# A change to a kernel

A Trainium2 kernel in Tile. Each change is traced through the code before it is run; then its result is given, and at the end why.

## The inputs

From the reference program:

~~~python
kernel_name = 'mk_gps_d1_gnn_r8_cf39e1'
~~~

The reference program's inputs, by name, type and shape:

~~~text
x: float32 [12500, 256]
src: int32 [200000]
dst: int32 [200000]
edge_weight: float32 [200000]
L0_gnn_W: float32 [256, 256]
L0_gnn_b: float32 [256]
L0_mix_Wqkv: float32 [1536, 256]
L0_mix_Wout: float32 [256, 512]
L0_mix_bout: float32 [256]
L0_ffn_gate_w: float32 [256, 8]
L0_ffn_gate_b: float32 [8]
L0_ffn_w1: float32 [8, 256, 1024]
L0_ffn_b1: float32 [8, 1024]
L0_ffn_w2: float32 [8, 1024, 256]
L0_ffn_b2: float32 [8, 256]
~~~

## The kernel

This version passes the check below. Parts that the changes do not touch are left out, as marked.

~~~python
from contextlib import ExitStack
import concourse.bass as bass
import concourse.tile as tile
from concourse import mybir
from concourse.bass import ds
from concourse._compat import with_exitstack
F32 = mybir.dt.float32
F32R = mybir.dt.float32r
BF = mybir.dt.bfloat16
I32 = mybir.dt.int32
AF = mybir.ActivationFunctionType
OP = mybir.AluOpType
# ... lines 13 to 16 left out
N, D, NE = 12500, 256, 200000
H, DH = 8, 64
E, F, CAP = 8, 1024, 1954
# ... lines 20 to 39 left out
RW = D + 4
# ... lines 41 to 44 left out
W = 4
# ... lines 46 to 48 left out
BIG = 1.0e6
FMAX = 3.4028234663852886e38
MAGIC = 12582912.0
@with_exitstack
def gps_layer(ctx: ExitStack, tc: tile.TileContext, x, src, dst, ew, gW, gb, Wqkv, Wout, bout,
              gate_w, gate_b, w1, b1, w2, b2, out):
    nc = tc.nc
    V, S, G, T, SY = nc.vector, nc.scalar, nc.gpsimd, nc.tensor, nc.sync
# ... lines 57 to 61 left out
    b1_d = dram.tile([E, 128, F // 128], F32, name="b1_d")
# ... lines 63 to 68 left out
    dif = cst.tile([128, 128], I32, name="dif")
    G.iota(dif, pattern=[[1, 128]], base=0, channel_multiplier=-1)
    ident = cst.tile([128, 128], F32, name="ident")
    V.tensor_scalar(ident, dif, 0.0, None, op0=OP.is_equal)
# ... lines 73 to 75 left out
    V.tensor_scalar(lows, dif, 0.0, None, op0=OP.is_gt)
    V.scalar_tensor_tensor(lows, identb, HOT, lows, op0=OP.mult, op1=OP.add)
    lowi = cst.tile([128, 128], BF, name="lowi")
    V.tensor_scalar(lowi, dif, 0.0, None, op0=OP.is_ge)
# ... lines 80 to 85 left out
    ut_i = cst.tile([128, CT, CT + 1], I32, name="ut_i")
    G.iota(ut_i, pattern=[[-1, CT], [1, CT + 1]], base=0, channel_multiplier=0)
    U = cst.tile([128, CT, CT + 1], BF, name="U")
    V.tensor_scalar(U, ut_i, 0.0, None, op0=OP.is_gt)
# ... lines 90 to 100 left out
    V.scalar_tensor_tensor(bhl, brow[:, 0], first, brow[:, 1], op0=OP.mult, op1=OP.add)
# ... lines 102 to 107 left out
    def split(hi, lo, v):
        S.activation(hi, v, AF.Copy)
        V.tensor_tensor(lo, v, hi, op=OP.subtract)
    def half(lo, h, l, v):
        if lo:
            V.tensor_tensor(l, v, h, op=OP.subtract)
        else:
            S.activation(h, v, AF.Copy)
    HL = ((0, 0), (0, 1), (1, 0))
    def mul3(p, lhs, rhs, first=True, last=True):
        for i, (h, k) in enumerate(HL):
            for c in range(2):
                T.matmul(p, lhs(h, c), rhs(k, c), start=(first and i == 0 and c == 0), stop=(last and i == 2 and c == 1))
    Mw = cst.tile([128, 2, 2, D], F32R, name="Mw")
    ga = ctx.enter_context(tc.tile_pool(name="ga", bufs=2))
    zr = ga.tile([128, 512], F32, name="zr", bufs=1)
    G.memset(zr, 0.0)
    def zero_fill(v):
        v = v.rearrange("a b -> (a b)").rearrange("(p q) -> p q", p=128)
        per = v.shape[1]
        for q in range(0, per, 512):
            n = min(per, q + 512) - q
            SY.dma_start(v[:, q:q + n], zr[:, :n])
            yield
# ... lines 132 to 138 left out
    with tc.tile_pool(name="ep0", bufs=1) as ep0:
        si = ep0.tile([EB, EC], I32, name="si")
        di = ep0.tile([EB, EC], I32, name="di")
# ... lines 142 to 146 left out
        V.tensor_scalar(sb, sf, 1.0 / B, -(B - 1) / (2 * B), op0=OP.mult, op1=OP.add)
        V.tensor_scalar(sb, sb, MAGIC, None, op0=OP.add)
        V.tensor_scalar(sb, sb, MAGIC, None, op0=OP.subtract)
        V.tensor_copy(sbh, sb)
        V.scalar_tensor_tensor(sf, sb, -float(B), sf, op0=OP.mult, op1=OP.add)
        V.tensor_copy(key, di)
        V.scalar_tensor_tensor(key, key, 128.0, sf, op0=OP.mult, op1=OP.add)
# ... lines 154 to 167 left out
    b1r = wp.tile([E * F // 128, 128], F32, name="b1r")
# ... lines 169 to 175 left out
    def sort_one(c):
# ... lines 177 to 179 left out
        V.tensor_tensor(d["O"], io4[:EB, None, :NS].to_broadcast([EB, 4, NS, 4]), wide(sbh[:, cs], NS),
                        op=OP.is_equal)
    def sort_hot(c):
        d = C[c]
        d["pf"] = sps.tile([NS, CT + 1], F32, name="pq")
        for t in range(CT):
            T.matmul(d["pf"], d["O"][:, t // 4, :, t % 4], U[:EB, t, :], start=(t == 0), stop=(t == CT - 1))
        d["oi"] = so.tile([NS, 1], I32, name="oi", bufs=6)
        of = so.tile([NS, 1], F32, name="of")
        V.tensor_scalar(of, cnt[:, 0:1], float(LCAP), 2.0, op0=OP.min, op1=OP.mult)
# ... lines 190 to 199 left out
    def sort_count(c, g):
        d = C[c]
        pc = d["pc", g] = sps.tile([EB, 4, NS], F32, name="pc")
        T.matmul(pc, lows[:EB, :EB], d["O"][:, g].rearrange("p s t -> p t s"), start=True, stop=False)
        for t in range(4):
            T.matmul(pc[:, t, :], d["cc"][:, 4 * g + t:4 * g + t + 1].to_broadcast([NS, EB]),
# ... lines 206 to 225 left out
    def sort_hit(c):
        d = C[c]
        d["R"] = so.tile([EB, 4, RC, 4], BF, name="R")
        V.tensor_tensor(d["R"], io4[:EB, None, :RC].to_broadcast([EB, 4, RC, 4]), wide(d["rk"], RC), op=OP.is_equal)
        d["Rm"] = so.tile([EB, 4, 4, RC, 2], F32, name="Rm")
    def sort_value(c, k):
        d = C[c]
        cs = slice(c * CT, (c + 1) * CT)
        V.tensor_tensor(d["Rm"][:, :, :, :, k], d["R"].rearrange("p g r t -> p g t r"),
                        (key, wv)[k][:, cs].rearrange("p (g t) -> p g t", t=4)[:, :, :, None].to_broadcast([EB, 4, 4, RC]),
                        op=OP.mult)
# ... lines 237 to 242 left out
    def sort_place(c, u):
# ... lines 244 to 246 left out
        for t in range(4 * u, 4 * u + 4):
            T.matmul(d["pm"], d["Of"][:, u, t % 4, :], d["Rm"][:, u, t % 4], start=(t == 0), stop=(t == CT - 1))
# ... lines 249 to 266 left out
    def sort_gen():
        for i in range(NCH + 3):
            for s, st in enumerate(STEPS):
# ... lines 270 to 272 left out
                yield (i - 2 if s >= 2 else i - 3), COST[s]
    sg = sort_gen()
    with tc.tile_pool(name="zp", bufs=2) as zp:
# ... lines 276 to 296 left out
        def ln_norm(g):
# ... lines 298 to 300 left out
            V.scalar_tensor_tensor(r[:, 1, :nb], mv.pop(g)[:, :nb, 0], -1.0, r[:, 0, :nb], op0=OP.mult, op1=OP.mult)
# ... lines 302 to 306 left out
        def ln_gen():
            ln_load(0)
            ln_load(4)
            for g in range(0, NT + 4, 4):
                if g < NT:
                    ln_stats(g)
                yield
# ... lines 314 to 317 left out
                yield
# ... lines 319 to 326 left out
        for k, _ in sg:
# ... lines 328 to 330 left out
            while lns < 58 * sdone0 / (8 * CH[1]):
# ... lines 332 to 335 left out
    at = wcst.enter_context(tc.tile_pool(name="at", bufs=2, side="right"))
# ... lines 337 to 365 left out
    def parts(k, q):
# ... lines 367 to 369 left out
        ki = ga.tile([128, GB, tb], I32, name="ki", padded_shape=[128, GB, max(TB[2] - TB[1], TB[3] - TB[2])])
        V.tensor_copy(ki[:, :ng], mt[:, :ng, :, 0])
        ds_ = ml[k, "dst", q] = ga.tile([128, GB, tb], I32, name="dsti", padded_shape=[128, GB, max(TB[2] - TB[1], TB[3] - TB[2])])
# ... lines 373 to 376 left out
    def fetch(k, i):
        b, t = divmod(i, TB[k + 1] - TB[k])
        q, j = divmod(b, GB)
# ... lines 380 to 383 left out
    def select(k, i):
        b, t = divmod(i, TB[k + 1] - TB[k])
        q, j = divmod(b, GB)
        sel[i] = ga.tile([128, B], F32, name="s1", bufs=7)
        V.tensor_scalar(sel[i], iof[:, :B], ml[k, "sl", q][:, j, t:t + 1], ml[k, "mt", q][:, j, t, 1:2],
                        op0=OP.is_equal, op1=OP.mult)
# ... lines 390 to 409 left out
    def gather(k, beside):
# ... lines 411 to 419 left out
        for i in range(nt):
            q, r = divmod(i, GB * tb)
# ... lines 422 to 430 left out
            p, t = divmod(i, 2 * tb)
# ... lines 432 to 435 left out
            T.matmul(acc[p][:, t // tb], sel.pop(i), gt.pop(i), start=(t % tb == 0), stop=(t % tb == tb - 1))
# ... lines 437 to 442 left out
    def attn_gen():
# ... lines 444 to 448 left out
        for a in range(8):
            p = aps.tile([128, 2, 128], F32, name="kvp")
            for c in range(2):
                T.matmul(p[:, c, :], wkv[:, a, c * 128:(c + 1) * 128], cent, start=True, stop=True)
            split(WkvT[:, 0, :, a * 128:(a + 1) * 128], WkvT[:, 1, :, a * 128:(a + 1) * 128], p)
            yield (440, 400, 400)
        for a in range(2):
            p = aps.tile([128, 2, 128], F32, name="kvp")
            for c in range(2):
                T.transpose(p[:, c, :], wg[:, a, c * 128:(c + 1) * 128], ident)
            split(WgT[:, 0, :, a * 128:(a + 1) * 128], WgT[:, 1, :, a * 128:(a + 1) * 128], p)
            yield (250, 400, 400)
        for a in range(4):
            p = aps.tile([128, 2, 128], F32, name="kvp")
            for c in range(2):
                T.transpose(p[:, c, :], wo[:, c, a * 128:(a + 1) * 128], ident)
            S.activation(WoT[:, a, :], p.rearrange("p a b -> p (a b)"), AF.Copy)
            yield (250, 0, 400)
        pb = aps.tile([128, 2, 128], F32, name="kvp")
        T.transpose(pb[:, 0, :64], b1r, ident[:64, :64])
        b1t = wp.tile([128, E, F // 128], F32, name="b1t")
# ... lines 470 to 474 left out
        yield (150, 300, 500)
        dots = aps.tile([128, 4, 128], F32, name="dots")
        xa, xt, sq, kv, ss = {}, {}, {}, {}, {}
        def load(b):
            xa[b] = at.tile([R, D], F32, name="xa", bufs=4)
            SY.dma_start(xa[b], xn_d[b * R:(b + 1) * R])
        def turn(b):
            p = px[b] = aps.tile([128, 2, R], F32, name="kvp") if "x" not in px else px["x"].tile(
                [128, 2, R], F32, name="py" if b % 2 else "pl")
            a = xa.pop(b)
            for c in range(2):
                T.transpose(p[:, c, :], a[:, c * 128:(c + 1) * 128], ident)
# ... lines 487 to 491 left out
        def project(b, u):
# ... lines 493 to 496 left out
            mul3(p, lambda h, c: xt[b][:, h, c, :], lambda h, c: WkvT[:, h, c, u * 512:(u + 1) * 512])
            S.activation(sq[b][:, u * 8:u * 8 + 8, :].rearrange("p a b -> p (a b)"), p, AF.Square)
            S.activation(kv[b][:, u], p, AF.Copy)
        def var(b):
            ss[b] = at.tile([R, 16], F32, name="ss")
            V.tensor_reduce(ss[b], sq.pop(b), axis=AX.X, op=OP.add)
            V.tensor_scalar(ss[b], ss[b], 1.0 / DH, EPS, op0=OP.mult, op1=OP.add)
            V.tensor_tensor(ss[b][:, :8], ss[b][:, :8], ss[b][:, 8:], op=OP.mult)
            S.activation(ss[b][:, :8], ss[b][:, :8], AF.Sqrt)
        def scale(b):
# ... lines 507 to 509 left out
            V.tensor_tensor(v, v, s[:, :8, None].to_broadcast([R, 8, DH]), op=OP.mult)
        def dot(b, hh):
            for h in hh:
                hs = slice(h * 128, h * 128 + 128)
                T.matmul(dots[:, h, :], kv[b][:, 0, hs], kv[b][:, 1, hs], start=(b == 0 and h == 0),
# ... lines 515 to 517 left out
        load(0)
        load(1)
        for i in range(NT + 3):
            if i + 2 < NT:
                load(i + 2)
            if is_tile(i):
                turn(i)
                yield (250, 0, 300)
# ... lines 526 to 529 left out
            yield (1330, 340, 1050)
# ... lines 531 to 534 left out
            yield (440, 1300, 100)
            if is_tile(i - 1):
                project(i - 1, 1)
            yield (1330, 0, 1050)
# ... lines 539 to 542 left out
            yield (440, 650, 0)
# ... lines 544 to 549 left out
        yield (0, 0, 0)
        for h in range(4):
            p = aps.tile([128, D], F32, name="kvp")
            T.matmul(p, db[:, h, :], Wq[:, h, :], start=True, stop=True)
            S.activation(Tt[:, h, :], p, AF.Copy)
            yield (440, 0, 0)
        for c in range(2):
            p = aps.tile([128, D], F32, name="kvp")
            for h in range(4):
                T.matmul(p, Tt[:, h, c * 128:(c + 1) * 128], WoT[:, h, :], start=(h == 0), stop=(h == 3))
            split(Mw[:, 0, c, :], Mw[:, 1, c, :], p)
            yield (1750, 300, 300)
# ... lines 562 to 565 left out
    def beside_sort(k, i, n):
        if i % 3 == 0:
            next(zrg, None)
        w0, w1 = left[k], left[k + 1]
        while sdone[0] < w0 + (w1 - w0) * (i + 1) / n:
            sdone[0] += 1
            spend(next(sg, (0, (0, 0, 0)))[1])
        while not ag.done and fits((1, 1, 1)):
# ... lines 574 to 581 left out
    V.tensor_scalar(ov[:, 0:1], cnt[:, 1:2], float(RC), None, op0=OP.is_gt)
    V.tensor_scalar(ov[:, 1:2], cnt[:, 0:1], float(LCAP), None, op0=OP.is_gt)
    po = sps.tile([2, NS], F32, name="pq")
    T.matmul(po, ov, ident[:NS, :NS], start=True, stop=True)
    o1 = so.tile([2, 1], F32, name="o1")
    V.tensor_reduce(o1, po, axis=AX.X, op=OP.max)
    po2 = sps.tile([1, 2], F32, name="pq")
    T.matmul(po2, o1, ident[:2, :2], start=True, stop=True)
    o2 = so.tile([1, 1], F32, name="o2")
    V.tensor_reduce(o2, po2, axis=AX.X, op=OP.max)
    bad = cst.tile([1, 1], I32, name="bad")
# ... lines 593 to 595 left out
    with tc.If(badv > 0):
        with tc.tile_pool(name="fb", bufs=1) as fb, tc.tile_pool(name="fbp", bufs=1, space=PSUM) as fbp:
# ... lines 598 to 600 left out
            with tc.For_i(0, EC) as i:
                s_i = fb.tile([EB, 1], I32, name="s_i")
                d_i = fb.tile([EB, 1], I32, name="d_i")
# ... lines 604 to 608 left out
                V.tensor_scalar(m, m, w_i, None, op0=OP.mult)
# ... lines 610 to 612 left out
                T.matmul(pe, s_f.to_broadcast([EB, EB]), ident[:EB, :EB], start=True, stop=True)
                eq = fb.tile([EB, EB], F32, name="eq")
                V.tensor_scalar(eq, pe, s_f, None, op0=OP.is_equal)
                pq = fbp.tile([EB, D], F32, name="pq")
                T.matmul(pq, eq, m, start=True, stop=True)
                low = fb.tile([EB, EB], F32, name="low")
                V.tensor_scalar(low, dif[:EB, :EB], 0.0, None, op0=OP.is_lt)
                V.tensor_tensor(low, low, eq, op=OP.mult)
                du = fb.tile([EB, 1], F32, name="du")
                V.tensor_reduce(du, low, axis=AX.X, op=OP.add)
                V.tensor_scalar(du, du, BIG, None, op0=OP.mult)
                w_x = fb.tile([EB, 1], I32, name="w_x")
# ... lines 625 to 631 left out
    cps = ctx.enter_context(tc.tile_pool(name="cps", bufs=1, space=PSUM))
# ... lines 633 to 638 left out
    V.tensor_scalar(rev, iof[:, :E], -1.0, float(E), op0=OP.mult, op1=OP.add)
    lim = rp.tile([128, E], F32, name="lim", bufs=1)
    V.tensor_scalar(lim, iof[:, :E], float(ES), float(CAP), op0=OP.mult, op1=OP.add)
    base = rp.tile([128, E], F32, name="base", bufs=1)
    V.tensor_scalar(base, iof[:, :E], float(ES), -1.0, op0=OP.mult, op1=OP.add)
# ... lines 644 to 646 left out
    V.tensor_scalar(there, tok, float(RL), None, op0=OP.is_le)
    RG = 4
    NG = -(-NT // RG)
    A = {}
# ... lines 651 to 672 left out
    def turn_h(i):
        h = A.pop(("h", i))
        p = A["ph", i] = cps.tile([128, 2, 2, R], F32, name="pl")
        for b in range(2):
            for c in range(2):
                T.transpose(p[:, b, c, :], h[:, b, c * 128:(c + 1) * 128], ident)
    def turned_h(i, lo):
        if not lo:
            A["ht", i] = rp.tile([128, 2, 2, 2, R], F32R, name="ht")
        half(lo, A["ht", i][:, 0], A["ht", i][:, 1], A["ph", i])
    def mix(i, b):
        if b == 0:
            A["py", i] = cps.tile([R, 2, D], F32, name="py")
        py = A["py", i]
        xt, ht = A["xt", i], A["ht", i]
        mul3(py[:, b], lambda h, c: xt[:, b, h, c, :], lambda h, c: Mw[:, h, c, :], last=False)
        mul3(py[:, b], lambda h, c: ht[:, h, b, c, :], lambda h, c: WgT[:, h, c, :], first=False, last=False)
        T.matmul(py[:, b], ones2[:, :R], bhl, start=False, stop=True)
    def stat(i):
# ... lines 692 to 695 left out
        V.tensor_tensor(row[:, j:j + 2, :D], A.pop(("py", i)), A.pop(("e", i)), op=OP.add)
# ... lines 697 to 711 left out
    def norm(q):
# ... lines 713 to 716 left out
        for j in range(n):
            V.tensor_scalar(nrm[:, j], row[:, j, :D], row[:, j, D:D + 1], row[:, j, D + 1:D + 2],
                            op0=OP.subtract, op1=OP.mult)
    def turn(i):
        q, j = i // 2, i % 2 * 2
        p = A["pt", i] = aps.tile([128, 2, 2, R], F32, name="dots")
        for b in range(2):
            for c in range(2):
                T.transpose(p[:, b, c, :], A["nrm", q][:, j + b, c * 128:(c + 1) * 128], ident)
# ... lines 726 to 728 left out
    def logit(i):
        pl = A["pl", i] = aps.tile([R, 2, E], F32, name="dots")
        lt = A.pop(("lt", i))
        for b in range(2):
            for c in range(2):
                T.matmul(pl[:, b], lt[:, b, c, :], gwt[:, c, :], start=(c == 0), stop=(c == 1))
# ... lines 735 to 744 left out
        V.tensor_reduce(mx, lg, axis=AX.X, op=OP.max)
        V.tensor_tensor(lg, lg, bc(mx), op=OP.subtract)
        S.activation(lg, lg, AF.Exp)
    def pick(q):
# ... lines 749 to 752 left out
        V.tensor_reduce(sm, lg, axis=AX.X, op=OP.add)
        V.reciprocal(sm, sm)
        V.tensor_tensor(lg, lg, bc(sm), op=OP.mult)
        V.tensor_reduce(pr, lg, axis=AX.X, op=OP.max)
        V.tensor_tensor(t3, lg, bc(pr), op=OP.is_equal)
        V.tensor_tensor(t3, t3, bce(rev), op=OP.mult)
        V.tensor_reduce(sm, t3, axis=AX.X, op=OP.max)
        oh = A["oh", q] = rp.tile([R, RG, E], F32, name="oh", bufs=3)
        V.tensor_tensor(oh, bce(rev), bc(sm), op=OP.is_equal)
        if q == NG - 1:
            n = nr(q)
            V.tensor_scalar(oh[:, n - 1], oh[:, n - 1], there[:R], None, op0=OP.mult)
# ... lines 765 to 769 left out
    def place(q):
        ohb = A.pop(("ohb", q))
        pp = A["pp", q] = aps.tile([R, RG + 1, E], F32, name="dots")
        T.matmul(pp, lowi[:R, :R], ohb[:, RG:], start=True, stop=False)
        for d in range(1, RG + 1):
            T.matmul(pp, onesb[:R, :R], ohb[:, RG - d:2 * RG + 1 - d], start=False, stop=(d == RG))
    def slot(q):
# ... lines 777 to 782 left out
        V.tensor_tensor(t3, t3, oh, op=OP.mult)
        V.tensor_reduce(s, t3, axis=AX.X, op=OP.add)
        V.tensor_tensor(t3, oh, bce(lim), op=OP.mult)
        V.tensor_reduce(e_, t3, axis=AX.X, op=OP.add)
        V.tensor_tensor(e_, s, e_, op=OP.is_ge)
        si = A["si", q] = rp.tile([R, RG], I32, name="rsi", bufs=3)
        V.scalar_tensor_tensor(si, e_, BIG, s, op0=OP.mult, op1=OP.add)
# ... lines 790 to 806 left out
    def row_gen():
        def ready(i):
            return kept[0] * B >= min(N, 2 * (i + 1) * R) or kept[0] == NB
        for i in range(2):
            while not ready(i):
                yield None
            load_pair(i)
            yield (0, 0, 0)
        for i in range(npair + 1):
            if i < npair:
                turn_h(i)
                yield (500, 0, 0)
                turned_h(i, False)
            if i:
                mix(i - 1, 1)
                yield (1400, 0, 600)
                if i + 1 < npair:
                    while not ready(i + 1):
                        yield None
                    load_pair(i + 1)
                q = (i - 1) // 2 - 4
                while q >= 0 and not (q in when and when[q] + LAG <= now["P"]):
                    yield None
            if i < npair:
                turned_h(i, True)
            if i:
                stat(i - 1)
                yield (0, 2100, 100)
            if i < npair:
                mix(i, 0)
                yield (1400, 600, 0)
            if i and (i % 2 == 0 or i == npair):
                while (i - 1) // 2 > fed[0] + 1:
                    yield None
# ... lines 841 to 843 left out
                yield (0, 1300, 100)
    sends = []
    due, fed = [0], [0]
    def route_gen():
        for q in range(NG):
            while normed[0] <= q:
                yield None
            for k in range(2 * q, min(2 * q + 2, npair)):
                turn(k)
                yield (500, 0, 0)
                turned(k)
                yield (0, 0, 600)
                logit(k)
                yield (120, 0, 0)
                bias(k)
            fed[0] = q + 1
            soft(q)
            yield (0, 400, 100)
            pick(q)
            yield (0, 1000, 0)
            place(q)
            yield (200, 0, 0)
            slot(q)
            yield (0, 1000, 0)
            sends.extend((q, j) for j in range(nr(q)))
    done = rp.tile([1, E], F32, name="done", bufs=1)
    V.memset(done, 0.0)
    incl = rp.tile([1, E, E], F32, name="incl", bufs=1)
    V.tensor_tensor(incl, iof[:1, :E, None].to_broadcast([1, E, E]), iof[:1, None, :E].to_broadcast([1, E, E]),
                    op=OP.is_ge)
    est = rp.tile([1, E], F32, name="est", bufs=1)
    V.tensor_scalar(est, iof[:1, :E], float(ES), -1.0, op0=OP.mult, op1=OP.add)
    def todo(counts, last):
        av, fl = rp.tile([1, E], F32, name="av"), rp.tile([1, E], F32, name="fl")
        V.tensor_tensor(av, counts, est, op=OP.subtract)
        if last:
            V.tensor_scalar(av, av, float(CAP), float(JR - 1), op0=OP.min, op1=OP.add)
        else:
            V.tensor_scalar(fl, av, float(CAP), float(JR - 1), op0=OP.is_ge, op1=OP.mult)
            V.scalar_tensor_tensor(av, av, float(CAP), fl, op0=OP.min, op1=OP.add)
        V.tensor_scalar(av, av, 1.0 / JR, -(JR - 1) / (2.0 * JR), op0=OP.mult, op1=OP.add)
        V.tensor_scalar(av, av, MAGIC, None, op0=OP.add)
        V.scalar_tensor_tensor(av, av, MAGIC, done, op0=OP.subtract, op1=OP.subtract)
        return av
    def choose(counts, n, last):
        def t(name, *sh):
            return rp.tile([1, *sh], F32, name=name)
        av = todo(counts, last)
        pr, cm, ej, tj, dj = t("pr", E), t("cm", W, E), t("ej", W), t("tj", W), t("dj", W)
        x3 = t("x3", E, E)
        w3 = t("w3", W, E)
        V.tensor_tensor(x3, incl, av[:, None, :].to_broadcast([1, E, E]), op=OP.mult)
        V.tensor_reduce(pr, x3, axis=AX.X, op=OP.add)
        jj = iof[:1, :W]
        V.tensor_tensor(cm, pr[:, None, :].to_broadcast([1, W, E]), jj[:, :, None].to_broadcast([1, W, E]), op=OP.is_le)
        V.tensor_reduce(ej, cm, axis=AX.X, op=OP.add)
        V.tensor_tensor(w3, cm, pr[:, None, :].to_broadcast([1, W, E]), op=OP.mult)
        V.tensor_reduce(tj, w3, axis=AX.X, op=OP.max)
        V.tensor_tensor(w3, ej[:, :, None].to_broadcast([1, W, E]), iof[:1, None, :E].to_broadcast([1, W, E]), op=OP.is_equal)
        V.tensor_tensor(w3, w3, done[:, None, :].to_broadcast([1, W, E]), op=OP.mult)
        V.tensor_reduce(dj, w3, axis=AX.X, op=OP.add)
        V.tensor_tensor(dj, dj, tj, op=OP.subtract)
        V.tensor_tensor(dj, dj, jj, op=OP.add)
        job = rp.tile([1, 2, W], I32, name="job", bufs=3)
        V.tensor_scalar(tj, ej, float(ES), None, op0=OP.mult)
        V.scalar_tensor_tensor(tj, dj, float(JR), tj, op0=OP.mult, op1=OP.add)
        V.tensor_scalar(job[:, 0], tj, float(NOJOB), None, op0=OP.min)
        V.tensor_scalar(job[:, 1], ej, float(E - 1), None, op0=OP.min)
        V.tensor_tensor(pr, pr, av, op=OP.subtract)
        V.tensor_scalar(pr, pr, -1.0, float(n), op0=OP.mult, op1=OP.add)
        V.tensor_scalar(pr, pr, 0.0, None, op0=OP.max)
        V.tensor_tensor(pr, pr, av, op=OP.min)
        V.tensor_tensor(done, done, pr, op=OP.add)
        spend((0, 2200, 0))
        return job
    JB = {}
    fx = {}
    def job_load(n, job, k):
        rv = nc.sync.value_load(job[0:1, 0, k:k + 1], min_val=0, max_val=NOJOB)
        ev = nc.sync.value_load(job[0:1, 1, k:k + 1], min_val=0, max_val=E - 1)
        xp = fx["pool"]
        rt = xp.tile([128, 2, RW], F32, name="rt", bufs=3)
        SY.dma_start(rt, rb_d[ds(rv, JR)].rearrange("(a p) c -> p a c", p=128))
        b1t = xp.tile([128, 8], F32, name="b1t", bufs=3)
        SY.dma_start(b1t, b1_d[ds(ev, 1)].rearrange("e p f -> p (e f)"))
        b2t = xp.tile([2, D], F32R, name="b2t", bufs=3)
        SY.dma_start(b2t.bitcast(F32), b2_d[ds(ev, 1)].rearrange("e h d -> (e h) d"))
        JB[n] = dict(rt=rt, ev=ev, b1=b1t, b2=b2t)
    def w_load(n, k, p):
        j = JB[n]
        t = j["ws", k, p] = fx["pool"].tile([128, 2, 256], F32, name="ws", bufs=6)
        if k == 1:
            SY.dma_start(t, w1[ds(j["ev"], 1), :, p * 256:p * 256 + 256].rearrange("e (a p) f -> p (e a) f", p=128))
        else:
# ... lines 938 to 952 stand in the diff
        nrm = j["nrm"] = fx["pool"].tile([128, 2, D], F32, name="jn", bufs=1)
        for i in range(2):
            V.tensor_scalar(nrm[:, i], rt[:, i, :D], rt[:, i, D:D + 1], rt[:, i, D + 1:D + 2],
                            op0=OP.subtract, op1=OP.mult)
    def job_turn(n):
        j = JB[n]
        j["x"] = fx["pool"].tile([128, 2, 2, 2, 128], F32R, name="xe")
        p = j["px"] = cps.tile([128, 2, 2, 128], F32, name="kvp")
        for i in range(2):
            for c in range(2):
                T.transpose(p[:, c, i, :], j["nrm"][:, i, c * 128:(c + 1) * 128], ident)
    def x_part(n, lo):
        j = JB[n]
        half(lo, j["x"][:, 0], j["x"][:, 1], j["px"])
    def job_up(n, p):
        j = JB[n]
        if p == 0:
# ... lines 970 to 977 stand in the diff
        fs = slice(2 * p, 2 * p + 2)
        if not lo:
            hf = j["hf", p] = fx["pool"].tile([128, 2, JR], F32, name="hf", bufs=3)
            for u in range(2):
                S.activation(hf[:, u], j["ph", p][:, u], AF.Relu, bias=j["b1"][:, 2 * p + u:2 * p + u + 1])
        half(lo, j["h"][:, 0, fs], j["h"][:, 1, fs], j["hf", p])
    def job_down(n, p):
        j = JB[n]
        if p == 0:
            j["py"] = cps.tile([128, 2, D], F32, name="jy")
        for i in range(2):
            if p == 0:
# ... lines 990 to 996 stand in the diff
        j["y"] = fx["pool"].tile([128, 2, D], F32, name="y", bufs=1)
        for i in range(2):
            S.activation(j["y"][:, i], j["py"][:, i], AF.Copy, scale=j["rt"][:, i, D + 2:D + 3])
# ... lines 1000 to 1021 stand in the diff
                             bounds_check=N - 1, oob_is_err=False)
        now["P"] += 1045
        if i:
            del JB[n]
# ... lines 1026 to 1031 stand in the diff
        for t in range(8 * n0 - 12, 8 * n1 + 5):
            n, s = divmod(t, 8)
            if is_job(n):
                if s < 4:
# ... lines 1036 to 1085 stand in the diff
        got = 0
        def load(n):
            nonlocal got, wave
            if n in JB:
                return True
            if n == got:
                k = n // W
                q = sent[0]
                if q < (WAVES[k] if k < len(WAVES) else NG):
                    return False
                w = min(W, NJ - n)
                wave = choose(snap[q - 1], w, q == NG)
                got += w
            job_load(n, wave, n % W)
            return True
        yield from jobs(0, NJ, load)
    streams = [Stream(f()) for f in (row_gen, route_gen, job_gen)]
    def work(limit):
        n = 0
        while n < limit and fits((1, 1, 1)):
            n += 1
            if not ag.done:
                if ag.step():
                    continue
                if ag.done:
                    wcst.close()
                    fx["stack"] = ctx.enter_context(ExitStack())
                    fx["pool"] = fx["stack"].enter_context(tc.tile_pool(name="xp", bufs=2, side="right"))
                continue
            if sends and now["P"] >= due[0]:
                send(*sends.pop(0))
                due[0] = now["P"] + 3000
            for g in streams:
                if not g.done and fits((1, 1, 1)):
                    g.step()
            return
    def beside_second(i, n):
        kept[0] = max(0, (i - 1) // (2 * (TB[3] - TB[2])) * 2)
        work(4)
    gather(2, beside_second)
    kept[0] = NB
    while sends or not all(g.done for g in streams):
        now["P"] += 1045
        work(4)
    av = todo(base[:1], True)
    nl = rp.tile([1, 1], F32, name="nl")
    V.tensor_reduce(nl, av, axis=AX.X, op=OP.add)
    V.tensor_scalar(nl, nl, 1.0 / W, (W - 1) / (2.0 * W), op0=OP.mult, op1=OP.add)
    V.tensor_scalar(nl, nl, MAGIC, None, op0=OP.add)
    nw = rp.tile([1, 1], I32, name="nw")
    V.tensor_scalar(nw, nl, MAGIC, None, op0=OP.subtract)
    nv = nc.values_load(nw[0:1, 0:1], min_val=0, max_val=E * (CAP // JR + 1) // W)
    with tc.For_i(0, nv):
        wave = choose(base[:1], W, True)
        def load(n):
            if n not in JB:
                job_load(n, wave, n)
            return True
        for _ in jobs(0, W, load):
            pass
_INS = ["x", "src", "dst", "edge_weight", "L0_gnn_W", "L0_gnn_b", "L0_mix_Wqkv", "L0_mix_Wout", "L0_mix_bout",
        "L0_ffn_gate_w", "L0_ffn_gate_b", "L0_ffn_w1", "L0_ffn_b1", "L0_ffn_w2", "L0_ffn_b2"]
def kernel(**inputs):
    import numpy as np
    import concourse.bacc as bacc
    from concourse.bass_utils import run_bass_kernel_spmd
    nc = bacc.Bacc("TRN2", target_bir_lowering=False, num_devices=1)
    arrays, args = {}, []
    for name in _INS:
        a = np.ascontiguousarray(inputs[name])
        arrays[f"in_{name}_dram"] = a
        args.append(nc.dram_tensor(f"in_{name}_dram", a.shape, mybir.dt.from_np(a.dtype), kind="ExternalInput").ap())
    args.append(nc.dram_tensor("out_0_dram", (N, D), F32, kind="ExternalOutput").ap())
    with tile.TileContext(nc) as tc:
        gps_layer(tc, *args)
    r = run_bass_kernel_spmd(nc, [arrays], core_ids=[0])
    return r.results[0]["out_0_dram"]
~~~

## The check

Each version is built for the chip and then run in the instruction-level simulator with its race detector on. The run must end, and the outputs must be finite and agree with the reference within bounds. A version can fail by a data race, a semaphore race, a deadlock, NaN or inf, wrong values, a read of memory that it has not written, or a refusal by the build. The simulator fills memory that was never written with NaN and refuses most reads of bytes that still belong to an earlier tile. Tile gives a tile its slot at its first write; tiles of one tag take their slots in the order in which the code first writes them, while other ready work may be reordered; a deadlock over slots is found when the kernel is built.

## Change 1, to the kernel above

~~~diff
--- before.py
+++ after.py
@@ -938,15 +938,9 @@
             SY.dma_start(t, w2[ds(j["ev"], 1), p * 256:p * 256 + 256].rearrange("e (a p) d -> p (e a) d", p=128))
     def w_part(n, k, p, lo):
         j = JB[n]
-        if k == 1:
-            if p == 0 and not lo:
-                j["w1"] = fx["pool"].tile([128, 2, 2, F], F32R, name="w1h", bufs=1)
-            w = j["w1"][:, :, :, p * 256:p * 256 + 256]
-        else:
-            if p == 0 and not lo:
-                j["w2"] = fx["pool"].tile([128, 2, 8, D], F32R, name="w2h", bufs=1)
-            w = j["w2"][:, :, 2 * p:2 * p + 2]
-        half(lo, w[:, 0], w[:, 1], j["ws", k, p])
+        if not lo:
+            j["wh", k, p] = fx["pool"].tile([128, 2, 2, 256], F32R, name=f"w{k}h{p}", bufs=1)
+        half(lo, j["wh", k, p][:, 0], j["wh", k, p][:, 1], j["ws", k, p])
     def job_norm(n):
         j = JB[n]
         rt = j["rt"]
@@ -970,8 +964,7 @@
             j["h"] = fx["pool"].tile([128, 2, 8, JR], F32R, name="hT", bufs=1)
         j["ph", p] = ph = (cps if p % 2 else aps).tile([128, 2, JR], F32, name="kvp")
         for u in range(2):
-            f = 2 * p + u
-            mul3(ph[:, u], lambda h, c: j["w1"][:, h, c, f * 128:(f + 1) * 128],
+            mul3(ph[:, u], lambda h, c: j["wh", 1, p][:, h, c, u * 128:(u + 1) * 128],
                  lambda h, c: j["x"][:, h, c].rearrange("p i r -> p (i r)"))
     def h_part(n, p, lo):
         j = JB[n]
@@ -990,7 +983,7 @@
                 T.matmul(j["py"][:, i], ones2, j["b2"], start=(i == 0), stop=False, skip_group_check=True)
             for f in (2 * p, 2 * p + 1):
                 for h, w in HL:
-                    T.matmul(j["py"][:, i], j["h"][:, h, f, i * 128:i * 128 + 128], j["w2"][:, w, f, :], start=False,
+                    T.matmul(j["py"][:, i], j["h"][:, h, f, i * 128:i * 128 + 128], j["wh", 2, p][:, w, f - 2 * p, :], start=False,
                              stop=(p == 3 and i == 1 and f == 7 and (h, w) == HL[-1]), skip_group_check=True)
     def y_part(n):
         j = JB[n]
@@ -1000,22 +993,23 @@
     def job_out(n, i):
         j = JB[n]
         xp = fx["pool"]
-        y, rt = j["y"][:, i], j["rt"][:, i]
+        y, rt = j["y"], j["rt"]
         if i == 0:
-            j["u"] = xp.tile([128, 2, D], F32, name="u", bufs=1)
+            u = j["u"] = xp.tile([128, 2, D], F32, name="u", bufs=1)
+            v = xp.tile([128, 2, D], F32, name="v", bufs=1)
+            V.tensor_scalar(u, y, FMAX, 1.0e4, op0=OP.is_gt, op1=OP.mult)
+            V.tensor_scalar(v, y, -FMAX, -1.0e4, op0=OP.is_lt, op1=OP.mult)
+            V.tensor_tensor(u, u, v, op=OP.add)
             j["tj"] = xp.tile([128, 2], I32, name="tj")
             ti = xp.tile([128, 2], F32, name="ti")
-            V.tensor_scalar(ti, j["rt"][:, :, D + 3], 0.0, BIG, op0=OP.is_equal, op1=OP.mult)
-            V.scalar_tensor_tensor(j["tj"], j["rt"][:, :, D + 3], -1.0, ti, op0=OP.add, op1=OP.add)
-        u = j["u"][:, i]
-        V.tensor_scalar(u, y, FMAX, 1.0e4, op0=OP.is_gt, op1=OP.mult)
-        v = xp.tile([128, D], F32, name="v", bufs=1)
-        V.tensor_scalar(v, y, -FMAX, -1.0e4, op0=OP.is_lt, op1=OP.mult)
-        V.tensor_tensor(u, u, v, op=OP.add)
-        fin = xp.tile([128, D], I32, name="v", bufs=1)
+            V.tensor_scalar(ti, rt[:, :, D + 3], 0.0, BIG, op0=OP.is_equal, op1=OP.mult)
+            V.scalar_tensor_tensor(j["tj"], rt[:, :, D + 3], -1.0, ti, op0=OP.add, op1=OP.add)
+            return
+        u = j["u"]
+        fin = xp.tile([128, 2, D], I32, name="v", bufs=1)
         V.tensor_scalar(fin, y, 0.0, 0.0, op0=OP.mult, op1=OP.is_equal)
         V.copy_predicated(u, fin, y)
-        V.tensor_tensor(u, u, rt[:, :D], op=OP.add)
+        V.tensor_tensor(u, u, rt[:, :, :D], op=OP.add)
     def job_put(n, i):
         j = JB[n]
         G.indirect_dma_start(out=out, out_offset=Off(ap=j["tj"][:, i:i + 1], axis=0), in_=j["u"][:, i], in_offset=None,
@@ -1026,6 +1020,16 @@
     def jobs(n0, n1, load):
         def is_job(n):
             return n0 <= n < n1
+        def w_parts(t):
+            n, s = divmod(t, 8)
+            l = []
+            if s >= 4:
+                l.append((n + 1, 1, s - 4))
+            if s >= 5:
+                l.append((n + 1, 2, s - 5))
+            if s == 0:
+                l.append((n, 2, 3))
+            return [w for w in l if is_job(w[0])]
         while not load(n0):
             yield None
         yield (0, 0, 0)
@@ -1036,50 +1040,38 @@
                     job_up(n, s)
                 else:
                     job_down(n, s - 4)
-            if s == 4 and is_job(n + 1):
-                job_norm(n + 1)
             if s == 5 and is_job(n + 1):
                 job_turn(n + 1)
-            m, r = divmod(t - 1, 8)
-            if r < 4 and is_job(m):
-                w_part(m, 2, r, True)
-            if r >= 4 and is_job(m + 1):
-                w_part(m + 1, 1, r - 4, True)
             if s == 7 and is_job(n + 1):
                 x_part(n + 1, True)
             m, r = divmod(t - 2, 8)
             if r < 4 and is_job(m):
                 h_part(m, r, True)
-            last = n == n1
-            if s in (1, 3) and n - 2 in JB:
-                for i in range(2) if last else (s == 3,):
-                    job_put(n - 2, int(i))
-            if last and s in (1, 2) or not last and s in (4, 7) and is_job(n - 1):
-                job_out(n - 1, int(s in (2, 7)))
-            if last and s in (3, 4):
+            for m, k, p in w_parts(t - 1):
+                w_part(m, k, p, True)
+            if s in (1, 2) and is_job(n - 1):
+                job_out(n - 1, s - 1)
+            if s in (3, 4) and is_job(n - 1):
                 job_put(n - 1, s - 3)
-            yield (1400, 1300, 0)
-            if s < 4 and is_job(n):
-                w_part(n, 2, s, False)
-            if s >= 4 and is_job(n + 1):
-                w_part(n + 1, 1, s - 4, False)
-            if s == 6 and is_job(n + 1):
-                x_part(n + 1, False)
+            if s == 4 and is_job(n + 1):
+                job_norm(n + 1)
+            yield (1400, 1500, 0)
             m, r = divmod(t - 1, 8)
             if r < 4 and is_job(m):
                 h_part(m, r, False)
             if s == 0 and is_job(n - 1):
                 y_part(n - 1)
+            if s == 6 and is_job(n + 1):
+                x_part(n + 1, False)
+            for m, k, p in w_parts(t):
+                w_part(m, k, p, False)
             if s == 7 and is_job(n + 2):
                 load(n + 2)
-            m, r = divmod(t + 4, 8)
-            if r < 4 and is_job(m):
-                w_load(m, 2, r)
-            if r >= 4 and is_job(m + 1):
-                while not load(m + 1):
+            for m, k, p in w_parts(t + 4):
+                while not load(m):
                     yield None
-                w_load(m + 1, 1, r - 4)
-            yield (0, 0, 1350)
+                w_load(m, k, p)
+            yield (0, 0, 1300)
     NJ = W * len(WAVES) + WEND
     def job_gen():
         wave = None
~~~

### Trace

1. The hunks, in order.
- `w_part`: tags `w1h` and `w2h` (16 KiB per partition each, bufs=1) become eight tags `w1h0`..`w2h3`, each `[128, 2, 2, 256]` F32R with bufs=1.
- `job_up` and `job_down`: they read `j["wh", 1, p]` and `j["wh", 2, p]` instead of `j["w1"]` and `j["w2"]`.
- `job_out`: call 0 now covers both halves of `u`, `v`, `tj` and returns. Call 1 does `fin`, the predicated copy and the add. Tag `v` grows from 1 KiB to 2 KiB.
- `w_parts`: a new table of (job, k, p) per step.
- The step loop: `job_norm` moves later within its step, `job_out` and `job_put` get new steps, the weight parts follow the table, and the yields carry other costs.

2. Indices of the weight tiles. For k=1, `w_load` gives `ws[part, a, f]` = w1 row a*128+part, column p*256+f. The tile keeps `[half, a, f]`. `job_up` reads `[:, h, c, u * 128:(u + 1) * 128]`, that is column (2p+u)*128, which is the old `f`. For k=2, `ws[part, a, d]` is row p*256+a*128+part. `job_down` with f in (2p, 2p+1) reads index f-2p in (0, 1), which is row f*128+part. Both match the old addressing. `half` gets `[128, 2, 256]` on all three operands, and the matmul operands keep a 128-column stationary slice or a 256-column moving slice. The lambdas are consumed inside `mul3`, so `u` and `p` are current.

3. Order of writing and reading the weights. Let a step be 8n+s.
- k=1 of job n+1, part p: high at 8n+4+p, low at 8n+5+p, read by `job_up(n+1, p)` at 8n+8+p. For p=3 that is high at 8n+7, low at 8n+8, read at 8n+11.
- k=2 of job n+1, part p: high at 8n+5+p (p=3 is s==0 of job n+1), low one step later, read at 8n+12+p. For p=0: 5, 6, 12. For p=3: 8, 9, 15.

Every read follows both writes under the name `"wh", k, p` in `JB` of that job.

4. Is a single-slot tile replaced while the previous job still needs it? `w1h0` of job n is last read at 8n and replaced at 8n+4. `w2h0` of job n is read by `job_down(n, 0)` at 8n+4 and replaced at 8n+5. `w2h3` is read at 8n+7 and replaced at 8n+8. Within a step the matmuls come first and high parts come after the first yield. No handle of an old tile is used after its successor's first write, and the successor's first write waits for the old accessors.

5. First trips and last trips. With n0=0, t runs from -12. At t=-8, `w_parts(-4)` has n=-1, s=4, giving (0, 1, 0): `load(0)` is already true and the `ws` tile is loaded. At t=-7, `w_parts(-3)` gives (0, 1, 1) and (0, 2, 0). At t=-4 the high part of (0, 1, 0) runs, at t=-3 its low part, and at t=0 `job_up(0, 0)`. The entry (n, 2, 3) at t=-8 has n=-1 and is filtered. At the end, t=8*n1+4 is the last step: s=4, `job_put(n1-1, 1)`, which deletes the job. `job_out(n1-1, 0)` and `(…, 1)` fall at 8*n1+1 and +2, and puts at +3 and +4. All jobs are finished and `JB` is empty, so the `For_i` body starts with `n not in JB`.

6. Suspicion: does `ws`, with bufs=6, now deadlock? Formerly one part was loaded per step and lived until the low part five steps later, so about five were alive. Now the parts per step for s=4, 5, 6, 7, 0 are 1, 2, 2, 2, 1. Loads at t=8n..8n+4 are w1p0; w1p1, w2p0; w1p2, w2p1; w1p3, w2p2; w2p3: eight loads, while the first slot is freed only by the low part of w1p0 at 8n+5. The seventh load (w2p2, traced at 8n+3) and the eighth (w2p3, at 8n+4) thus have to wait for readers traced later.

7. Follow that wait. Load 7 needs the low part of w1p0. That part needs load 1 and its high part, which needs slot `w1h0`, freed by `job_up(n, 0)` at 8n, which needs job n's own `w1` and `xe`. Load 8 needs the low part of w1p1, which needs load 2 and `w1h1`, freed by `job_up(n, 1)` at 8n+1. That matmul needs a `kvp` slot and parts of job n only. Nothing in these chains uses w2p2 or w2p3 of job n+1. Loads 9 and on belong to job n+2, and by then the readers of 1 to 8 depend only on loads 1 to 8 and job n. The tag's write order (1, 2, 3, …) agrees with its release order, since low parts follow the same table.

8. Could the SP queue close a cycle, with load 7 ahead of a row load that the vector engine wants before the low part? A slot is given at the first write, and ready work on another engine may go ahead of a write whose slot is not free. The low part itself, on the vector engine, is such work. No data or slot dependency runs back to load 7, so this likely costs overlap, not termination.

9. `load(m)` in the new inner loop. Each list holds one job number: n+1 for s>=4, n for s==0. The first request for a new job is at t+4 with s=4, as before, and `load(n + 2)` at s==7 precedes it. So the calls of `load` still advance one job at a time and `wave` is the matching one. `rt`, with three slots: job n+3's is asked for at 8n+15, job n's last read is `job_out(n, 1)` at 8n+10.

10. `job_out`. `y_part(n-1)` at 8n writes both halves before call 0 at 8n+1. Call 0 writes all of `u`, then `v`, then adds; `fin` takes the `v` slot at 8n+2, after the last read of `v`. `V.copy_predicated(u, fin, y)` has three `[128, 2, 256]` operands, with mask I32 as before. `rt[:, :, :D]` is a row-strided `[128, 2, 256]` view in SBUF, legal for the vector engine, and all operands use 128 partitions from the same start. Puts at 8n+3 and 8n+4 follow the full result. The next `u` is written at 8n+9, `y` at 8n+8, both after. `tj` is written in call 0.

11. Hidden activations and PSUM. `h_part` low for p=3 is at 8n+5, read at 8n+7. `hT` of job n+1 is first written at 8n+9, after `job_down(n, 3)`. `jy` is read at 8n+8 and retaken at 8n+12. `px` in `cps` `kvp` is written at 8n+5, after the high `h_part` of p=3 at 8n+4 read the earlier tile, and is read at 8n+6 and 8n+7 before `job_up(n+1, 1)`. `job_norm(n+1)` at 8n+4 still precedes `job_turn` at 8n+5. The start and stop flags are untouched; the Trainium skill says `first_mm` clears the written bits of a whole bank, and the group order in each bank is unchanged.

12. Space: eight tiles of 4 KiB equal the former 32 KiB, and `v` adds 1 KiB. The total over all pools cannot be formed, since tiles of other pools are left out; a narrow risk remains there.

13. Weighing. The riskiest new access is the eight-deep `ws` prefetch on six slots; it closes through `if s < 4:` with `job_up(n, s)`, whose matmuls free the `w1h` slots without any later load. Weight indexing, single-slot replacement, the prologue, the tail and the output stage all come out consistent. The forecast is that the version passes, with slot pressure and the extra 1 KiB as the remaining doubts.

Verdict before the run: it passes the check (chance of passing: 77 in 100).

### Result

The version passed the check.

## Why change 1 passed

A near version deadlocked:

~~~text
DeadlockException: Deadlock detected!
Tile w2h_28831 (needed by I-28832, InstActivation from kernel.py::115) is waiting for a slot of tag 'w2h' (without tag= or offset=, a tile's tag is its name) of pool 'xp' (bufs=1); all of that tag's slots are held by w2h_27986.
Tile g_28980 (needed by I-28983, InstDMACopy from kernel.py::381) is waiting for a slot of tag 'g' (without tag= or offset=, a tile's tag is its name) of pool 'ga' (bufs=12); all of that tag's slots are held by g_28729, g_28751, g_28772, g_28807, g_28821, g_28833, g_28862, g_28877, g_28905, g_28913, g_28949, g_28958.
[cut]
~~~

From that version to this one:

~~~diff
--- before.py
+++ after.py
@@ -939,13 +939,7 @@
     def w_part(n, k, p, lo):
         j = JB[n]
-        if k == 1:
-            if p == 0 and not lo:
-                j["w1"] = fx["pool"].tile([128, 2, 2, F], F32R, name="w1h", bufs=1)
-            w = j["w1"][:, :, :, p * 256:p * 256 + 256]
-        else:
-            if p == 0 and not lo:
-                j["w2"] = fx["pool"].tile([128, 2, 8, D], F32R, name="w2h", bufs=1)
-            w = j["w2"][:, :, 2 * p:2 * p + 2]
-        half(lo, w[:, 0], w[:, 1], j["ws", k, p])
+        if not lo:
+            j["wh", k, p] = fx["pool"].tile([128, 2, 2, 256], F32R, name=f"w{k}h{p}", bufs=1)
+        half(lo, j["wh", k, p][:, 0], j["wh", k, p][:, 1], j["ws", k, p])
     def job_norm(n):
         j = JB[n]
@@ -971,6 +965,5 @@
         j["ph", p] = ph = (cps if p % 2 else aps).tile([128, 2, JR], F32, name="kvp")
         for u in range(2):
-            f = 2 * p + u
-            mul3(ph[:, u], lambda h, c: j["w1"][:, h, c, f * 128:(f + 1) * 128],
+            mul3(ph[:, u], lambda h, c: j["wh", 1, p][:, h, c, u * 128:(u + 1) * 128],
                  lambda h, c: j["x"][:, h, c].rearrange("p i r -> p (i r)"))
     def h_part(n, p, lo):
@@ -991,5 +984,5 @@
             for f in (2 * p, 2 * p + 1):
                 for h, w in HL:
-                    T.matmul(j["py"][:, i], j["h"][:, h, f, i * 128:i * 128 + 128], j["w2"][:, w, f, :], start=False,
+                    T.matmul(j["py"][:, i], j["h"][:, h, f, i * 128:i * 128 + 128], j["wh", 2, p][:, w, f - 2 * p, :], start=False,
                              stop=(p == 3 and i == 1 and f == 7 and (h, w) == HL[-1]), skip_group_check=True)
     def y_part(n):
~~~

The place most likely to break is the weight prefetch. `w_parts` now splits k=2, part 0 of job n+1 at 8n+5, while `job_down(n, 2)` and `job_down(n, 3)` still run at 8n+6 and 8n+7. The line that keeps this right is `j["wh", k, p] = fx["pool"].tile([128, 2, 2, 256], F32R, name=f"w{k}h{p}", bufs=1)`. Each part has its own tag, so `w2h0` waits only for `job_down(n, 0)` at 8n+4; parts 1 and 2 are freed one step before they are replaced at 8n+6 and 8n+7, and part 3 is read at 8n+7 and replaced at 8n+8.

The near version kept `name="w2h", bufs=1` for all four parts. Its new tile was first written at 8n+5 by the activation in `half`, although the old one was still to be read by `job_down(n, 2)` and `job_down(n, 3)`. The message shows this wait: `w2h_28831`, needed by I-28832, an InstActivation, with the slot held by `w2h_27986`.

How the wait became a ring through `g_28980` is cut; likely the blocked activation held up work that the remaining matmuls needed. The rule comes from the message and the code: a one-slot tag stays held until its old tile's last reader. The build found the deadlock, so no program reached a chip.

The trace in hindsight. The forecast was right. Step 4 decided it: "`w2h0` of job n is read by `job_down(n, 0)` at 8n+4 and replaced at 8n+5". With one tile the last reader would be `job_down(n, 3)` at 8n+7.

Step 13 ranks the `ws` prefetch as riskiest; the near run failed on `w2h`, the risk that step 4 had closed. The `ws` count holds: eight loads by 8n+4, six slots, first release at 8n+5.

Step 8 rested partly on a guess, because SP work in left-out lines was not traced. The pass settles for the checker the slot-pressure doubt and the extra 1 KiB of `v`.

To carry over. When a schedule moves the writes of a partitioned one-slot tile earlier, compare each part's first write with the last read of whatever holds that tag's slot. A single tile over all parts holds its slot until the last part's reader; one tile and tag per part is freed part by part.
